# A change to a kernel

A Trainium2 kernel in raw Bass. Each change is traced through the code before it is run; then its result is given, and at the end why.

## The inputs

From the reference program:

~~~python
kernel_name = 'mk_gnn_resnorm_d1_gnn_r8_258065'
_drawn_inputs = setup_inputs
def setup_inputs(seed: int=0):
    np.random.seed(seed)
    _w = jnp.asarray
    def _rec_inputs():
        import jax
        import jax.numpy as jnp
        _gk = jax.random.key(seed)
        x = -0.0003713 + 1 * jax.random.normal(jax.random.fold_in(_gk, 1), (6250, 256), jnp.float32)
        src = jax.random.randint(jax.random.fold_in(_gk, 2), (100000,), 0, 6250, jnp.int32)
        dst = jax.random.randint(jax.random.fold_in(_gk, 3), (100000,), 0, 6250, jnp.int32)
        _o = jnp.argsort(dst, stable=True)
        src = src[_o]
        dst = dst[_o]
        edge_type_5 = jax.random.randint(jax.random.fold_in(_gk, 12), (100000,), 0, 5, jnp.int32)
        return (x, src, dst, edge_type_5)
    x, src, dst, edge_type_5 = _rec_inputs()
    def _L0_gnn_setup():
        import jax, jax.numpy as jnp
        import numpy as np
        N = 6250
        E = 100000
        IN = 256
        HEADS = 4
        OUT = 64
        R = 5
        HD = HEADS * OUT
        key = jax.random.key(seed)
        ks = jax.random.split(key, 10)
        x = jax.random.normal(ks[0], (N, IN), jnp.float32)
        src = jax.random.randint(ks[1], (E,), 0, N, jnp.int32)
        dst = jax.random.randint(ks[2], (E,), 0, N, jnp.int32)
        edge_index = jnp.stack([src, dst])
        edge_type = jax.random.randint(ks[3], (E,), 0, R, jnp.int32)
        wlim = float(np.sqrt(6.0 / (IN + HD)))
        blim = float(1.0 / np.sqrt(IN))
        Wq = jax.random.uniform(ks[4], (R, IN, HD), jnp.float32, -wlim, wlim)
        Wk = jax.random.uniform(ks[5], (R, IN, HD), jnp.float32, -wlim, wlim)
        Wv = jax.random.uniform(ks[6], (R, IN, HD), jnp.float32, -wlim, wlim)
        bq = jax.random.uniform(ks[7], (R, HD), jnp.float32, -blim, blim)
        bk = jax.random.uniform(ks[8], (R, HD), jnp.float32, -blim, blim)
        bv = jax.random.uniform(ks[9], (R, HD), jnp.float32, -blim, blim)
        bias = jnp.zeros((HD,), jnp.float32)
        return {'x': x, 'edge_index': edge_index, 'edge_type': edge_type, 'Wq': Wq, 'bq': bq, 'Wk': Wk, 'bk': bk, 'Wv': Wv, 'bv': bv, 'bias': bias}
    _L0_gnn_all = _L0_gnn_setup()
    _L0_gnn_in = {k: v for k, v in _L0_gnn_all.items() if k in ('Wq', 'bq', 'Wk', 'bk', 'Wv', 'bv', 'bias')}
    del _L0_gnn_all
    return {'x': x, 'src': src, 'dst': dst, 'edge_type_5': edge_type_5, 'L0_gnn_Wq': _L0_gnn_in['Wq'], 'L0_gnn_bq': _L0_gnn_in['bq'], 'L0_gnn_Wk': _L0_gnn_in['Wk'], 'L0_gnn_bk': _L0_gnn_in['bk'], 'L0_gnn_Wv': _L0_gnn_in['Wv'], 'L0_gnn_bv': _L0_gnn_in['bv'], 'L0_gnn_bias': _L0_gnn_in['bias']}
def setup_inputs(seed=0):
    import zlib
    import numpy as np
    out = dict(_drawn_inputs(seed))
    spreads = {'L0_gnn_bias': (0.0, 0.1)}
    factors = {'L0_gnn_bq': 3.653, 'L0_gnn_bk': 8.0}
    for name, (base, spread) in spreads.items():
        noise = np.random.default_rng([zlib.crc32(name.encode()), seed]).standard_normal(out[name].shape)
        drawn = base * np.exp(spread * noise) if base else spread * noise
        out[name] = jnp.asarray(drawn.astype(out[name].dtype))
    for name, factor in factors.items():
        out[name] = (out[name] * factor).astype(out[name].dtype)
    return out
~~~

## The kernel

This version passes the check below. Parts that the changes do not touch are left out, as marked.

~~~python
from contextlib import ExitStack
import concourse.bass as bass
from concourse import mybir
P = 128
def gnn_kernel(nc, x, src, dst, etype, Wq, bq, Wk, bk, Wv, bv, bias, out):
    f32, i32, u16, bf16 = mybir.dt.float32, mybir.dt.int32, mybir.dt.uint16, mybir.dt.bfloat16
    ALU, ACT, AX = mybir.AluOpType, mybir.ActivationFunctionType, mybir.AxisListType
    DVE, SPE = mybir.EngineType.DVE, mybir.EngineType.SP
    N, C = x.shape
    R = Wq.shape[0]
    H = 4
    D = C // H
    E = src.shape[0]
    KC = C // P
    NT = -(-N // P)
    LASTN = N - (NT - 1) * P
    SCALE = float(D) ** -0.5
    EPS = 1e-5
    BIG = 1.0e38
    UNITS = 3 * R
    QC = -(-R // 2)
    NOQ = NT * QC
    NO = NOQ + NT * R
    CH = 2 * C
    SRCS = 8192
    F = 1024
    FH = F // P
    T = 800
    FULL = E // T
    assert FULL * T == E and T + NT <= F and 96 < FULL <= P
    DUM = NT
    PAD = 1.9999998807907104
    HI = 8192
    DUMMY = R * SRCS
    G = 32
    NCK = -(-(E + P * NT) // (P * G))
    TT = NCK * G
    USED = -(-(E + P * NT) // P)
    SB = 4
    NSB = TT // SB
    PERC = G // SB
    LAG = 12
    KL = 5
    KS = 19
    KSTEP = next(k for k in range(1, KS) if k * KL % KS == 1)
    QS = 3
    W = P + 2
    ACCW = P * NT
    N0MAX = P * (NT - 1)
    assert TT - SB < USED <= TT
    RB = 32
    ROWS = -(-USED // FH)
    BLK = -(-(N * R + ROWS + ROWS * (RB - 1)) // (RB * P))
    NQ = BLK * RB
    EASE = 72
    assert F % RB == 0 and FH * P == F
    kv_tab = nc.dram_tensor("kv_tab", (R * N, 2 * C), f32).ap()
    q_tab = nc.dram_tensor("q_tab", (N * R, C), f32).ap()
    q_seg = nc.dram_tensor("q_seg", (NQ * P, C), f32).ap()
    seg_tab = nc.dram_tensor("seg_tab", (P * F // RB, RB), i32).ap()
    rel_tab = nc.dram_tensor("rel_tab", (P, F), bf16).ap()
    base_tab = nc.dram_tensor("base_tab", (P, FH), i32).ap()
# ... lines 63 to 66 left out
    NET = []
    TURNS = []
    cur = 1
    def add_layer(kind, dist):
        nonlocal cur
        NET.append((kind, dist, 0, cur))
        NET.append((kind, dist, 1, cur))
        cur = 1 - cur
# ... lines 75 to 94 left out
    OS = None
    for o in range(NO):
# ... lines 97 to 106 left out
        elif OS is None and pe_at >= sort_at + 100:
            OS = o
    OA = QC * (OS // QC + 1)
    OP = OS - 3
    assert OP not in turn_at and OP > max(turn_at)
    Z = NOQ - 3
    assert OS < OA < NOQ and Z + 15 + NCK + 4 < NO, Z
    ctx = ExitStack()
    with ctx:
        def sb(name, shape, dt=f32):
            return ctx.enter_context(nc.sbuf_tensor(name, shape, dt))
        def sem(name):
            return ctx.enter_context(nc.semaphore(name))
        ident = sb("ident", [P, P])
        iota_f = sb("iota_f", [P, W])
        eps_t = sb("eps_t", [P, 1])
        part_f = sb("part_f", [P, 1])
        kvidx = sb("kvidx", [P, TT], i32)
        base_row = sb("base_row", [1, TT], i32)
        n0i = sb("n0i", [1, TT], i32)
        reci = sb("reci", [1, 2 * NCK], i32)
        same = sb("same", [P, NCK - 1])
        nrel = sb("nrel", [P, TT])
        XF = sb("XF", [P, NCK, P + 1], bf16)
        PEN = sb("PEN", [P, P + 1], bf16)
        anyc = sb("anyc", [P, NCK, 4])
        recM = sb("recM", [P, 2, 32])
        recD = sb("recD", [P, 2, 32])
        recS = sb("recS", [P, 2, 32])
        recT = sb("recT", [P, 2, 2, 32])
        acc = sb("acc", [P, 2, ACCW])
        REGION = 34650
        region = sb("region", [P, REGION])
        top = 0
        def cut(words):
            nonlocal top
            top += words
            assert top <= REGION, top
            return region[:, top - words:top]
        w_sb = cut(KC * UNITS * C).rearrange("p (k u c) -> p k u c", k=KC, c=C)
        b_sb = cut(2 * R * C)
        b3 = cut(R * C // 2)[0:3].bitcast(bf16)
        XS = 4
        x_sb = cut(XS * C).rearrange("p (s c) -> p s c", s=XS)
        stage_q = cut(2 * R * C).rearrange("p (s w) -> p s w", s=2)
        PQ = 14
        pq = cut(PQ * C).rearrange("p (s c) -> p s c", s=PQ)
        stage = cut(2 * 2 * R * C).rearrange("p (s w) -> p s w", s=2)
        bq_sb = stage[:, 1, 0:R * C]
        keys = [cut(F), cut(F)]
        lof, real, segi_w, is_head, is_tail = cut(TT), cut(TT), cut(TT), cut(TT), cut(TT)
        segi = segi_w.bitcast(i32)
        src_i, dst_i, typ_i = lof.bitcast(i32)[:, 0:T], real.bitcast(i32)[:, 0:T], segi[:, 0:T]
        signs = cut(7 * P).rearrange("p (k n) -> p k n", k=7)
        bits_i = cut(8 * P).bitcast(i32).rearrange("p (k n) -> p k n", k=8)
        part_i = cut(2).bitcast(i32)
        odd = cut(1)
        dum_i = cut(DUM).bitcast(i32)
        segp = cut(TT + 1)
        sel0, selL, shiftm, wrapm = cut(P), cut(P), cut(P), cut(P)
        iota_i = cut(W).bitcast(i32)
# ... lines 168 to 174 left out
        other = keys[cur]
        nodef = other[:, 0:TT]
        XT = bits_i.rearrange("p k n -> p (k n)").bitcast(f32)[:, 0:TT + 1]
        n0f = signs.rearrange("p k n -> p (k n)")[0:1, 0:TT]
        pqf, st0, st1 = pq.rearrange("p s c -> p (s c)"), stage[:, 0, :], stage[:, 1, R * C:2 * R * C]
        rk, word, place = keys[cur], pqf[:, 0:F].bitcast(i32), pqf[:, F:2 * F].bitcast(i32)
# ... lines 181 to 189 left out
        RING = SB * KS * C
# ... lines 191 to 206 left out
        XQ = 8
# ... lines 208 to 228 left out
        sums = ctx.enter_context(nc.psum_tensor("sums", [P, 4, 512], f32))
        bank = [sums[:, i, :] for i in range(4)]
        pairs = ctx.enter_context(nc.psum_tensor("pairs", [P, 2, 512], f32))
        bank += [pairs[:, i, :] for i in range(2)]
        bank += [ctx.enter_context(nc.psum_tensor(f"bank{i}", [P, 512], f32)) for i in (6, 7)]
# ... lines 234 to 247 left out
        s_tabs, s_list, s_base = sem("s_tabs"), sem("s_list"), sem("s_base_row")
        s_pq = [sem(f"s_pq{i}") for i in range(PQ)]
        s_pqout = [sem(f"s_pqout{i}") for i in range(PQ)]
        s_kvout = [sem("s_kvout0"), sem("s_kvout1")]
        s_qout = [sem("s_qout0"), sem("s_qout1")]
# ... lines 253 to 257 left out
        s_got = [sem(f"s_got{i}") for i in range(KL)]
        s_gotq = [sem(f"s_gotq{i}") for i in range(QS)]
        s_rel = [sem(f"s_rel{i}") for i in range(QS)]
        s_oht, s_lift, s_mul, s_sc = sem("s_oht"), sem("s_lifted"), sem("s_mul"), sem("s_sc")
        s_ST, s_S, s_ends, s_rowT, s_row, s_cr, s_carT, s_car = (
            sem("s_ST"), sem("s_S"), sem("s_ends"), sem("s_rowT"), sem("s_row"), sem("s_cr"), sem("s_carT"), sem("s_car"))
        s_M, s_d, s_exp, s_D, s_al, s_aT, s_alT = (sem("s_M"), sem("s_d"), sem("s_exp"), sem("s_D"), sem("s_al"),
                                                    sem("s_aT"), sem("s_alT"))
        s_oh = sem("s_oh")
        s_pay, s_agg, s_acc, s_rec, s_recc = sem("s_pay"), sem("s_agg"), sem("s_acc"), sem("s_rec"), sem("s_recc")
        s_r1, s_r2, s_r3, s_r4, s_r5, s_r6, s_r7, s_r8, s_r9, s_r10 = (sem(f"s_rec_{n}") for n in (
            "turned", "picked", "spread", "diff", "exp", "scaled", "sum", "vturned", "v", "back"))
        s_racc = sem("s_rec_added")
        s_xf = [sem(f"s_xf{i}") for i in range(XQ)]
        s_xb, s_yp = sem("s_xb"), sem("s_yp")
        s_of = [sem(f"s_of{i}") for i in range(8)]
        s_y, s_var, s_std, s_norm, s_o = sem("s_y"), sem("s_var"), sem("s_std"), sem("s_norm"), sem("s_o")
        class Chain:
            def __init__(self, eng, sem):
                self.eng, self.sem, self.n = eng, sem, 0
            def go(self, ins):
                self.n += 1
                ins.then_inc(self.sem, 1)
            def join(self):
                self.eng.wait_ge(self.sem, self.n)
            def __call__(self, ins):
                self.go(ins)
                self.join()
        def chunk(o):
            if o < NOQ:
                c0 = (o % QC) * CH
                return o // QC, 2 * R * C + c0, min(CH, R * C - c0)
            return (o - NOQ) // R, (o - NOQ) % R * CH, CH
        def wait_evicted(eng, o):
            if o < OA:
                eng.wait_ge(s_evA, o + 1)
            else:
                eng.wait_ge(s_evD, o - OA + 1)
        def gathered(s):
            return 16 * SB * (s // KL + 1) - (16 * (TT - USED) if s == NSB - 1 else 0)
        def spot(s):
            return KSTEP * s % KS
        def piece(s):
            c, k = (s + 1) // PERC - 1, (s + 1) % PERC
            return (c, k) if 0 <= c < NCK else (0, PERC)
        def done_chunks(j):
            done = (j - EASE) * (NO - NOQ) // NQ
            return NOQ - OA + done if done > 0 else 0
        def wait_pq_out(eng):
            for i in range(PQ):
                eng.wait_ge(s_pqout[i], 16 * len(range(i, NQ, PQ)))
        def nodes(t):
            return P if t < NT - 1 else LASTN
        def group(g):
            assert NT % 4 == 1
            k = min(4, NT - 4 * g)
            return (P if 4 * g + k < NT else LASTN), 4 * (g % 2), k
        def parts(t):
            return ((0, P),) if t < NT - 1 else ((0, LASTN // 16 * 16), (LASTN // 16 * 16, LASTN))
        block = ctx.enter_context(nc.Block())
        @block.gpsimd
        def _(pool):
            c = Chain(pool, s_pool)
            def diagonal(t, base, step):
                c(nc.gpsimd.memset(t[:], 0.0))
                c(nc.gpsimd.affine_select(out=t[:], in_=t[:], compare_op=ALU.not_equal, fill=1.0,
                                          base=base, pattern=[[step, P]], channel_multiplier=1))
# ... lines 325 to 353 left out
            for b in range(BLK):
                pool.indirect_dma_start(seg_list[:, b * RB:(b + 1) * RB], None, seg_tab,
                                        bass.IndirectOffsetOnAxis(ap=blk_i[:, b:b + 1], axis=0)).then_inc(s_list, 16)
            pool.wait_ge(s_list, 16 * BLK)
            pool.wait_ge(s_qout[0], 16 * (NT // 2 + 2))
            pool.wait_ge(s_qout[1], 16 * (NT // 2))
            for j in range(NQ):
                if done_chunks(j) > 0:
                    pool.wait_ge(s_evD, done_chunks(j))
                if j >= PQ:
                    pool.wait_ge(s_pqout[j % PQ], 16 * (j // PQ))
                pool.indirect_dma_start(pq[:, j % PQ, :], None, q_tab,
                                        bass.IndirectOffsetOnAxis(ap=seg_list[:, j:j + 1], axis=0)
                                        ).then_inc(s_pq[j % PQ], 16)
            pool.wait_ge(s_ready, 1)
            for s in range(NSB):
                if s >= KS - KL:
                    pool.wait_ge(s_agg, SB * (s - KS + KL + 1))
                if s >= KL:
                    pool.wait_ge(s_mul, s - KL + 1)
# ... lines 374 to 388 left out
        def _(sp):
            def load_x(t):
                n = nodes(t)
                sp.dma_start(x_sb[0:n, t % XS, :], x[t * P:t * P + n, :]).then_inc(s_x[t % XS], 16)
# ... lines 393 to 409 left out
            def keep_queries(j):
                sp.wait_ge(s_pq[j % PQ], 16 * (j // PQ + 1))
                sp.dma_start(q_seg_rows[j // RB, j % RB], pq[:, j % PQ, :]).then_inc(s_pqout[j % PQ], 16)
            for t in range(NT):
                if t + XS < NT:
# ... lines 415 to 425 left out
            for s in range(NSB):
# ... lines 427 to 434 left out
                for i in range(SB):
                    sp.dma_start(qring[:, s % QS, i, :], q_seg[bass.ds(at[i], P), :]).then_inc(s_gotq[s % QS], 16)
            sp.wait_ge(s_lift, NSB)
            sp.dma_start(bias_sb[:], bias.rearrange("(o c) -> o c", o=1).broadcast_to([P, C])).then_inc(s_bias, 16)
            def load_xf(t):
                for lo, hi in parts(t):
                    sp.dma_start(xf[lo:hi, t % XQ, :], x[t * P + lo:t * P + hi, :]).then_inc(s_xf[t % XQ], 16)
# ... lines 442 to 455 left out
        def _(pe):
            pe.wait_ge(s_const, 1)
            def turn_x(t):
                n = nodes(t)
                pe.wait_ge(s_x[t % XS], 16 * (t // XS + 1))
                if t > 0:
                    pe.wait_ge(s_xTc, t)
                for k in range(KC):
                    done = nc.tensor.transpose(bank[4][:, k * P:k * P + n], x_sb[0:n, t % XS, k * P:(k + 1) * P],
                                               ident[0:n, 0:n])
                done.then_inc(s_xT, 1)
            def turn_keys(m):
                entry, kind, b = TURNS[m]
                pe.wait_ge(s_sort, entry)
                if m >= 2 and kind == "toT":
                    pe.wait_ge(s_back, m // 2)
                for half in (1, 0) if kind == "toR" else (0, 1):
                    for f in range(4):
                        fh = 4 * half + f
                        done = nc.tensor.transpose(bank[5 + half][:, f * P:(f + 1) * P],
                                                   keys[b][:, fh * P:(fh + 1) * P], ident[:])
                    done.then_inc(s_turn, 1)
            def prefix():
                pe.wait_ge(s_nblk, 1)
                nc.tensor.matmul(bank[7][:, 0:1], tri[:], nblk[:], start=True, stop=True)
                nc.tensor.matmul(bank[7][:, P:2 * P], nblk[:].broadcast_to([P, P]), tri[:], start=True, stop=True
                                 ).then_inc(s_prefix, 1)
            def cast_rows():
                pe.wait_ge(s_node, 1)
                nc.tensor.matmul(bank[5][:, 0:512], sel0[:], nodef[:, 0:512], start=True, stop=True)
                nc.tensor.matmul(bank[6][:, 0:TT - 512], sel0[:], nodef[:, 512:TT], start=True, stop=True)
                for u, (who, whose, first) in enumerate(((sel0, segp[:, 1:], 0), (selL, segp[:, 1:], G - 1),
                                                         (sel0, nodef, 0), (selL, nodef, G - 1))):
                    done = nc.tensor.matmul(bank[7][:, u * NCK:(u + 1) * NCK], who[:], whose[:, first:TT:G],
                                            start=True, stop=True)
                done.then_inc(s_cast, 1)
            def shift_rows():
                pe.wait_ge(s_castc, 1)
                for b, lo, hi in ((5, 0, 512), (6, 512, TT)):
                    nc.tensor.matmul(bank[b][:, 0:hi - lo], shiftm[:], segp[:, lo + 1:hi + 1], start=True, stop=False)
                    done = nc.tensor.matmul(bank[b][:, 0:hi - lo], wrapm[:], segp[:, lo:hi], start=False, stop=True)
                done.then_inc(s_shift, 1)
            def turn_same(k):
                pe.wait_ge(s_rep, k + 1)
                if k >= 2:
                    pe.wait_ge(s_X, k - 1)
                b = bank[5 + k % 2]
                nc.tensor.transpose(b[:, 0:P], by_head[:, k % 2, :], ident[:])
                nc.tensor.transpose(b[:, P:P + 1], by_head_next[:, k % 2, :], ident[0:1, 0:1]).then_inc(s_XR, 1)
# ... lines 505 to 538 left out
            def turn_rows(c, m):
                pe.wait_ge(s_ends, 2 * c + m + 1)
                for u, col in enumerate((ends[:, 0, P - 1:P], ends[:, 1, 0:1],
                                         anyc[:, c, 2 - 2 * m:3 - 2 * m], anyc[:, c, 3 - 2 * m:4 - 2 * m])):
                    done = nc.tensor.transpose(bank[7][0:1, u * P:(u + 1) * P], col, ident[:])
                done.then_inc(s_rowT, 1)
            def turn_carries(c, m):
                pe.wait_ge(s_cr, 2 * c + m + 1)
                nc.tensor.transpose(bank[7][:, 0:1], cfw[:, 0:P], ident[0:1, 0:1])
                nc.tensor.transpose(bank[7][:, 1:2], cbw[:, 1:P + 1], ident[0:1, 0:1]).then_inc(s_carT, 1)
            def weights_a(s):
                c, k = piece(s)
                if k == 1:
                    turn_rows(c, 0)
                if k == 3:
                    turn_carries(c, 1)
            def weights_b(s):
                c, k = piece(s)
                if k == 0:
                    pe.wait_ge(s_sc, s + 1)
                    nc.tensor.transpose(bank[6][:, 0:P], sc[:, c % 2, :, :].rearrange("p h g -> p (h g)"), ident[:]
                                        ).then_inc(s_ST, 1)
                if k == 1:
                    turn_carries(c, 0)
                if k == 2:
                    turn_rows(c, 1)
                if k == 3:
                    pe.wait_ge(s_al, c + 1)
                    nc.tensor.transpose(bank[6][:, P:2 * P], al[:], ident[:]).then_inc(s_aT, 1)
            def aggregate(q, tiles):
                if tiles[0] == 0:
                    pe.wait_ge(s_pay, q + 1)
                    pe.wait_ge(s_oh, q + 1)
                    if q > 0:
                        pe.wait_ge(s_acc, SB * q)
                        pe.wait_ge(s_rec, q)
                for i in tiles:
                    for h in range(2):
                        done = nc.tensor.matmul(bank[i][:, h * W:(h + 1) * W], ring_v[:, i, spot(q), h * P:(h + 1) * P],
                                                oneh[:, q % 2, i, :], start=True, stop=True)
                    done.then_inc(s_agg, 1)
            def lift(s):
                pe.wait_ge(s_gotq[s % QS], 16 * SB * (s // QS + 1))
                pe.wait_ge(s_oht, s + 1)
                if s > 0:
                    pe.wait_ge(s_mul, s)
                for i in range(SB):
                    done = nc.tensor.matmul(qk[:, i, :], oht[:, s % 2, i * P:(i + 1) * P], qring[:, s % QS, i, :],
                                            start=True, stop=True)
                done.then_inc(s_lift, 1)
            pe.wait_ge(s_ready, 1)
            for s in range(NSB + LAG):
                q = s - LAG + 1
                if s < NSB:
                    lift(s)
                weights_a(s)
                if 0 <= q < NSB:
                    aggregate(q, (0, 1))
                weights_b(s)
                if 0 <= q < NSB:
                    aggregate(q, (2, 3))
            pe.wait_ge(s_acc, TT)
            pe.wait_ge(s_recc, NCK)
            for u, t in enumerate((recM, recD, recS)):
                done = nc.tensor.transpose(bank[6][0:64, u * P:(u + 1) * P], t[:].rearrange("p s c -> p (s c)"), ident[:])
            done.then_inc(s_r1, 1)
            pe.wait_ge(s_r2, 1)
            for h in range(H):
                done = nc.tensor.transpose(bank[7][0:64, h * 64:(h + 1) * 64],
                                           M4[0:64, h:h + 1].broadcast_to([64, 64]), ident[0:64, 0:64])
            done.then_inc(s_r3, 1)
# ... lines 610 to 622 left out
            for t in range(NT):
# ... lines 624 to 627 left out
                for half in range(2):
                    done = nc.tensor.matmul(y[0:n, half * P:(half + 1) * P], acc[:, half, t * P:t * P + n], ident[:],
                                            start=True, stop=True)
                done.then_inc(s_yp, 1)
        @block.scalar
        def _(act):
# ... lines 634 to 639 left out
            def copy_xT(t):
                n = nodes(t)
                act.wait_ge(s_xT, t + 1)
                nc.scalar.copy(acc[:, :, t * P:t * P + n],
                               bank[4][:, 0:C].rearrange("p (k n) -> p k n", k=KC)[:, :, 0:n]).then_inc(s_xTc, 1)
            def evict(o):
                t, c0, w = chunk(o)
                n = nodes(t)
                if o < NOQ and o % QC == 0 and t >= 2:
                    act.wait_ge(s_qout[t % 2], 16 * (t // 2))
                if o >= NOQ and (o - NOQ) % R == 0 and t >= 2:
                    act.wait_ge(s_kvout[t % 2], 16 * (t // 2))
                act.wait_ge(s_proj, o + 1)
                to = stage_q[0:n, t % 2, c0 - 2 * R * C:c0 - 2 * R * C + w] if o < NOQ else stage[0:n, t % 2, c0:c0 + w]
                nc.scalar.copy(to, bank[o % 4][0:n, 0:w]).then_inc(s_evA, 1)
            def store_kv(t):
                last = NOQ + R * (t + 1) - 1
                if last - R + 1 < OA:
                    wait_evicted(act, min(last, OA - 1))
                if last >= OA:
                    wait_evicted(act, last)
                for lo, hi in parts(t):
                    act.dma_start(kv_rows[t * P + lo:t * P + hi, :, :],
                                  stage[lo:hi, t % 2, :].rearrange("p (r c) -> p r c", r=R)).then_inc(s_kvout[t % 2], 16)
            def repeat_heads(k):
                act.wait_ge(s_XT, 1)
                if k >= 2:
                    act.wait_ge(s_XR, k - 1)
                nc.scalar.copy(by_head_next[:, k % 2, :].rearrange("p (h g) -> p h g", h=H),
                               XT[0:1, k * G + 1:(k + 1) * G + 1].unsqueeze(1).broadcast_to([1, H, G]))
                nc.scalar.copy(by_head[:, k % 2, :].rearrange("p (h g) -> p h g", h=H),
                               XT[:, k * G:(k + 1) * G].unsqueeze(1).broadcast_to([P, H, G])).then_inc(s_rep, 1)
            copy_xT(0)
            for o in range(NO):
# ... lines 674 to 677 left out
                if o in turn_at and TURNS[turn_at[o]][1] == "toR":
                    m = turn_at[o]
                    act.wait_ge(s_turn, 2 * m + 1)
                    nc.scalar.copy(keys[1 - TURNS[m][2]][:, 512:1024], bank[6][:]).then_inc(s_back, 1)
                if Z + 13 <= o < Z + 13 + NCK:
                    k = o - Z - 13
                    act.wait_ge(s_XR, k + 1)
                    nc.scalar.copy(XF[:, k, :], bank[5 + k % 2][:, 0:P + 1]).then_inc(s_X, 1)
                if Z + 12 <= o < Z + 12 + NCK:
                    repeat_heads(o - Z - 12)
# ... lines 688 to 694 left out
            def move_rows(n):
                act.wait_ge(s_rowT, n)
                nc.scalar.copy(rows[:], bank[7][0:1, :].rearrange("p (d n) -> p d n", d=4)).then_inc(s_row, 1)
            def move_carries(n):
                act.wait_ge(s_carT, n)
                nc.scalar.copy(car[:], bank[7][:, 0:2]).then_inc(s_car, 1)
            def weights_a(s):
                c, k = piece(s)
                if k == 1:
                    move_rows(2 * c + 1)
                if k == 2:
                    act.wait_ge(s_d, c + 1)
                    nc.scalar.activation(x_ex[:], d_sb[:], ACT.Exp, scale=SCALE).then_inc(s_exp, 1)
                    nc.scalar.copy(recM[:, :, c], M_sb[:, 0:P:P - 1])
                if k == 3:
                    move_carries(2 * c + 2)
            def weights_b(s):
                c, k = piece(s)
                if k == 0:
                    act.wait_ge(s_ST, c + 1)
                    nc.scalar.copy(S_sb[:], bank[6][:, 0:P]).then_inc(s_S, 1)
                if k == 1:
                    move_carries(2 * c + 1)
                if k == 2:
                    move_rows(2 * c + 2)
                if k == 3:
                    act.wait_ge(s_D, c + 1)
                    nc.scalar.copy(recD[:, :, c], D_sb[:, 0:P:P - 1])
                    act.wait_ge(s_aT, c + 1)
                    nc.scalar.copy(alT[:], bank[6][:, P:2 * P].rearrange("p (h g) -> p h g", h=H)).then_inc(s_alT, 1)
            def payload(q, tiles):
                if tiles[0] == 0:
                    act.wait_ge(s_alT, q // PERC + 1)
                    act.wait_ge(s_got[q % KL], gathered(q))
                for i in tiles:
                    g = SB * (q % PERC) + i
                    for h in range(H):
                        done = nc.scalar.activation(ring_v[:, i, spot(q), h * D:(h + 1) * D],
                                                    ring_v[:, i, spot(q), h * D:(h + 1) * D], ACT.Copy,
                                                    scale=alT[:, h, g:g + 1])
                if tiles[-1] == SB - 1:
                    done.then_inc(s_pay, 1)
            act.wait_ge(s_ready, 1)
            for s in range(NSB + LAG):
                q = s - LAG + 1
                if 0 <= q < NSB:
                    payload(q, (0, 1))
                weights_a(s)
                if 0 <= q < NSB:
                    payload(q, (2, 3))
                weights_b(s)
            act.wait_ge(s_r4, 1)
            nc.scalar.activation(w4[0:64, :], d4[0:64, :], ACT.Exp, scale=SCALE).then_inc(s_r5, 1)
            def normalize(t):
                n = nodes(t)
                act.wait_ge(s_norm, t // 4 + 1)
                if t >= 8:
                    act.wait_ge(s_of[t % 8], 16 * (t // 8))
                nc.scalar.activation(of[0:n, t % 8, :], ys[0:n, t % 8, :], ACT.Identity,
                                     bias=shift[0:n, t % 8:t % 8 + 1], scale=rstd[0:n, t % 8:t % 8 + 1]
                                     ).then_inc(s_o, 1)
# ... lines 756 to 763 left out
        def _(dve):
# ... lines 765 to 775 left out
            dve.wait_ge(s_const, 1)
            c.go(nc.vector.tensor_scalar(first[:, T:T + DUM, 1], dum_i[:], float(HI), None, ALU.add))
            c(nc.vector.tensor_scalar(part_i[:, 1:2], part_i[:, 0:1], 1, None, ALU.bitwise_and))
            c.go(nc.vector.tensor_scalar(odd[:], part_i[:, 1:2], -2.0, 1.0, ALU.mult, ALU.add))
# ... lines 780 to 815 left out
            def indices(step):
# ... lines 817 to 834 left out
                if step == 4:
                    nc.vector.tensor_scalar(nodef[:], nodef[:], float(P * NT), None, ALU.min).then_inc(s_node, 1)
                    dve.wait_ge(s_node, 1)
                    c(nc.vector.tensor_scalar(n0i[:], nodef[0:1, :], float(N0MAX), None, ALU.min))
                rel = lof
                if step == 7:
# ... lines 841 to 847 left out
                    c.go(nc.vector.tensor_scalar(reci.rearrange("p (s c) -> p s c", s=2), both[0:1, 2:4, :],
                                                 float(ACCW - 2), None, ALU.min))
                    c(nc.vector.tensor_copy(same[:], both[:, 3, 0:NCK - 1]))
                    c.go(nc.vector.tensor_tensor(same[:], same[:], both[:, 2, 1:NCK], ALU.is_equal))
                    nc.vector.tensor_copy(recS[:, :, 0:NCK], both[:, 0:2, :]).then_inc(s_castc, 1)
                    dve.wait_ge(s_castc, 1)
                    c.join()
                seg3 = segp[:, 1:TT + 1].rearrange("p (c g) -> p c g", g=G)
                if step == 8:
                    head = recS[:, 0, 0:NCK].unsqueeze(2).broadcast_to([P, NCK, G])
                    c(nc.vector.tensor_tensor(is_head.rearrange("p (c g) -> p c g", g=G), seg3, head, ALU.is_equal))
                    c(nc.vector.tensor_tensor(is_head[:], is_head[:], real[:], ALU.mult))
                if step == 9:
                    tail = recS[:, 1, 0:NCK].unsqueeze(2).broadcast_to([P, NCK, G])
                    c(nc.vector.tensor_tensor(is_tail.rearrange("p (c g) -> p c g", g=G), seg3, tail, ALU.is_equal))
                    c(nc.vector.tensor_tensor(is_tail[:], is_tail[:], real[:], ALU.mult))
                if step == 10:
                    c(nc.vector.tensor_tensor(is_tail[:], is_tail[:], is_head[:], ALU.is_gt))
                    c(nc.vector.tensor_tensor(nrel[:, 0:NCK], recS[:, 0, 0:NCK], recS[:, 1, 0:NCK], ALU.not_equal))
                    c(nc.vector.scalar_tensor_tensor(out=recS[:, 1, 0:NCK], in0=recS[:, 1, 0:NCK], scalar=1.0,
                                                     in1=nrel[:, 0:NCK], op0=ALU.add, op1=ALU.mult))
                    c(nc.vector.tensor_scalar(recS[:, 1, 0:NCK], recS[:, 1, 0:NCK], -1.0, None, ALU.add))
                if step == 11:
                    dve.wait_ge(s_shift, 1)
                    c.go(nc.vector.tensor_tensor(XT[:, 0:512], segp[:, 1:513], bank[5][:], ALU.is_equal))
                    c(nc.vector.tensor_tensor(XT[:, 512:TT], segp[:, 513:TT + 1], bank[6][:, 0:TT - 512], ALU.is_equal))
                    nc.vector.memset(XT[0:1, 0:TT + 1:G], 0.0).then_inc(s_XT, 1)
                if step == 12:
                    c(nc.vector.tensor_tensor(real[:], real[:], is_head[:], ALU.subtract))
                    c(nc.vector.tensor_tensor(real[:], real[:], is_tail[:], ALU.subtract))
                if step == 13:
                    c(nc.vector.scalar_tensor_tensor(out=nrel[:], in0=rel[:], scalar=1.0, in1=real[:],
                                                     op0=ALU.subtract, op1=ALU.mult))
                    c(nc.vector.tensor_scalar(nrel[:], nrel[:], -1.0, -1.0, ALU.mult, ALU.add))
                if step == 14:
                    c(nc.vector.scalar_tensor_tensor(out=nrel[:], in0=is_head[:], scalar=float(P + 1), in1=nrel[:],
                                                     op0=ALU.mult, op1=ALU.add))
                    c(nc.vector.scalar_tensor_tensor(out=nrel[:], in0=is_tail[:], scalar=float(P + 2), in1=nrel[:],
                                                     op0=ALU.mult, op1=ALU.add))
                if step == 15 + NCK:
                    dve.wait_ge(s_X, NCK)
                    c.go(nc.vector.tensor_reduce(anyc[:, :, 0], XF[:, :, 0:P], AX.X, ALU.min))
                if step == 16 + NCK:
                    c(nc.vector.tensor_reduce(anyc[:, :, 1], XF[:, :, 1:P + 1], AX.X, ALU.min))
                    c(nc.vector.tensor_scalar(anyc[:, :, 2:4], anyc[:, :, 0:2], 1.0, BIG, ALU.subtract, ALU.mult))
            def ranks():
                lo = rk.bitcast(u16).rearrange("p (f z) -> p f z", z=2)[:, :, 0]
                c.go(nc.vector.tensor_scalar(seg_r[:], rk.bitcast(i32), 13, 0xFFFF,
                                             ALU.logical_shift_right, ALU.bitwise_and))
                c.go(nc.vector.tensor_scalar(cum[:], lo, float(DUMMY), None, ALU.is_lt))
                c.go(nc.vector.tensor_scalar(tri[:], iota_f[:, 0:P], part_f[:, 0:1], None, ALU.is_gt))
                c(nc.vector.memset(first_r[:, 0:1], 1.0))
# ... lines 900 to 903 left out
                c.go(nc.vector.tensor_scalar(base_l[:], cum[:, 0:F:P], 1.0, 0.0, ALU.subtract, ALU.max))
                c(nc.vector.tensor_scalar(cmp32[:], iota_f[:, 0:RB], float(RB), cum[:, F - 1:F], ALU.mult, ALU.is_lt))
                nc.vector.tensor_reduce(nblk[:], cmp32[:], AX.X, ALU.add).then_inc(s_nblk, 1)
                nc.vector.scalar_tensor_tensor(out=rel_b.rearrange("p (f n) -> p f n", n=P),
# ... lines 908 to 974 left out
            def turned_one_hot(s):
                dve.wait_ge(s_rel[s % QS], 16 * (s // QS + 1))
                if s >= 2:
                    dve.wait_ge(s_lift, s - 1)
                nc.vector.tensor_scalar(oht[:, s % 2, :], bcr[:, s % QS, :], part_f[:, 0:1], None, ALU.is_equal
                                        ).then_inc(s_oht, 1)
            def scores(s):
                dve.wait_ge(s_got[s % KL], gathered(s))
                dve.wait_ge(s_lift, s + 1)
                if s > 0:
                    dve.wait_ge(s_sc, s)
                nc.vector.tensor_tensor(prod, ring_k[:, :, spot(s), :], qk, ALU.mult).then_inc(s_mul, 1)
                dve.wait_ge(s_mul, s + 1)
                g = SB * (s % PERC)
                nc.vector.tensor_reduce(sc[:, (s // PERC) % 2, :, g:g + SB].rearrange("p h g -> p g h"),
                                        prod.rearrange("p i (h d) -> p i h d", h=H), AX.X, ALU.add).then_inc(s_sc, 1)
            def scans(to, data, flags, op, start):
                c.go(nc.vector.tensor_tensor_scan(to[:, 0, :], flags[:, 0:P], data[:], start[0], op[0], op[1]))
                return nc.vector.tensor_tensor_scan(to[:, 1, ::-1], flags[:, P:0:-1], data[:, ::-1], start[1],
                                                    op[0], op[1])
            def carries(k, m, op):
                dve.wait_ge(s_row, 2 * k + m + 1)
                c.go(nc.vector.tensor_tensor_scan(cfw[:, 1:P + 1], rows[:, 2, :], rows[:, 0, :], 0.0, op[0], op[1]))
                nc.vector.tensor_tensor_scan(cbw[:, P - 1::-1], rows[:, 3, ::-1], rows[:, 1, ::-1], 0.0, op[0], op[1]
                                             ).then_inc(s_cr, 1)
            peak, total = (ALU.add, ALU.max), (ALU.mult, ALU.add)
            def weights_a(s):
                k, age = piece(s)
                if age == 1:
                    c(nc.vector.tensor_scalar(PEN[:], XF[:, k, :], 1.0, BIG, ALU.subtract, ALU.mult))
                    dve.wait_ge(s_S, k + 1)
                    scans(ends, S_sb, PEN, peak, (-BIG, -BIG)).then_inc(s_ends, 1)
                if age == 2:
                    dve.wait_ge(s_car, 2 * k + 1)
                    c(scans(full, S_sb, PEN, peak, (car[:, 0:1], car[:, 1:2])))
                    c(nc.vector.tensor_tensor(M_sb[:], full[:, 0, :], full[:, 1, :], ALU.max))
                    nc.vector.tensor_tensor(d_sb[:], S_sb[:], M_sb[:], ALU.subtract).then_inc(s_d, 1)
                if age == 3:
                    carries(k, 1, total)
            def weights_b(s):
                k, age = piece(s)
                if age == 1:
                    carries(k, 0, peak)
                if age == 2:
                    dve.wait_ge(s_exp, k + 1)
                    scans(ends, x_ex, XF[:, k, :], total, (0.0, 0.0)).then_inc(s_ends, 1)
                if age == 3:
                    dve.wait_ge(s_car, 2 * k + 2)
                    c(scans(full, x_ex, XF[:, k, :], total, (car[:, 0:1], car[:, 1:2])))
                    c(nc.vector.tensor_tensor(D_sb[:], full[:, 0, :], full[:, 1, :], ALU.add))
                    nc.vector.tensor_tensor(D_sb[:], D_sb[:], x_ex[:], ALU.subtract).then_inc(s_D, 1)
                    dve.wait_ge(s_D, k + 1)
                    c(nc.vector.reciprocal(al[:], D_sb[:]))
                    nc.vector.tensor_tensor(al[:], al[:], x_ex[:], ALU.mult).then_inc(s_al, 1)
            def one_hot(q):
                for i in range(SB):
                    t = q * SB + i
                    done = nc.vector.tensor_scalar(oneh[:, q % 2, i, :], iota_f[:], nrel[:, t:t + 1], None, ALU.is_equal)
                done.then_inc(s_oh, 1)
            def accumulate(q):
                _, at = nc.values_load_multi_w_load_instructions(
                    n0i[0:1, q * SB:(q + 1) * SB], engines=[DVE], min_val=0, max_val=N0MAX,
                    skip_runtime_bounds_check_because="the program limits them")
                for i in range(SB):
                    t = q * SB + i
                    dve.wait_ge(s_agg, t + 1)
                    if t > 0:
                        dve.wait_ge(s_acc, t)
                    nc.vector.tensor_tensor(acc[:, :, bass.ds(at[i], P)], acc[:, :, bass.ds(at[i], P)],
                                            bank[i][:, 0:2 * W].rearrange("p (h n) -> p h n", h=2)[:, :, 0:P], ALU.add
                                            ).then_inc(s_acc, 1)
                nc.vector.tensor_reduce(recP[:, q % PERC, :].rearrange("p (h r) -> p h r", h=2),
                                        sums[:, :, 0:2 * W].rearrange("p i (h n) -> p h n i", h=2)[:, :, P:W, :],
                                        AX.X, ALU.add).then_inc(s_rec, 1)
                if q % PERC == PERC - 1:
                    dve.wait_ge(s_rec, q + 1)
                    nc.vector.tensor_reduce(recT[:, :, :, q // PERC],
                                            recP.rearrange("p s (h r) -> p h r s", h=2), AX.X, ALU.add
                                            ).then_inc(s_recc, 1)
            PART = 784
            for s in range(NSB + LAG):
                q = s - LAG + 1
                if s < ACCW // PART:
                    c(nc.vector.memset(acc[:, :, s * PART:(s + 1) * PART], 0.0))
                if s == 0:
                    turned_one_hot(0)
                if s + 1 < NSB:
                    turned_one_hot(s + 1)
                if 0 <= q < NSB:
                    one_hot(q)
                weights_a(s)
                if q > 0:
                    accumulate(q - 1)
                weights_b(s)
                if s < NSB:
                    scores(s)
            dve.wait_ge(s_agg, TT)
            dve.wait_ge(s_r1, 1)
            turned = bank[6]
            for to, u in ((M4, 0), (D4, 1)):
                pick = turned[0:64, u * P:(u + 1) * P].rearrange("r (h g) -> r h g", h=H)
                c.go(nc.vector.tensor_copy(to[0:32, :], pick[0:32, :, 0]))
                c.go(nc.vector.tensor_copy(to[32:64, :], pick[32:64, :, G - 1]))
            c.join()
            nc.vector.tensor_copy(segc[0:64, :], turned[0:64, 2 * P:2 * P + 1]).then_inc(s_r2, 1)
            dve.wait_ge(s_r2, 1)
# ... lines 1081 to 1104 left out
            c(nc.vector.tensor_tensor(pairV[:, :, 0, 0:NCK - 1], tails, pairV[:, :, 0, 0:NCK - 1], ALU.add))
            def add_record(j, at, width, values):
                if j > 0:
                    dve.wait_ge(s_racc, j)
                nc.vector.tensor_tensor(acc[:, :, bass.ds(at, width)], acc[:, :, bass.ds(at, width)], values, ALU.add
                                        ).then_inc(s_racc, 1)
# ... lines 1111 to 1125 left out
            def moments(t):
                n = nodes(t)
                dve.wait_ge(s_yp, t + 1)
                dve.wait_ge(s_xb, t + 1)
                if t >= 8:
                    dve.wait_ge(s_o, t - 7)
                nc.vector.tensor_tensor(ys[0:n, t % 8, :], bank[t % 4][0:n, 0:C], xf[0:n, t % XQ, :], ALU.add
                                        ).then_inc(s_y, 1)
                dve.wait_ge(s_y, t + 1)
                c(nc.vector.bn_stats(stats[0:n, t % 2, :], ys[0:n, t % 8, :]))
                nc.vector.bn_aggr(mv[0:n, t % 8, :], stats[0:n, t % 2, :]).then_inc(s_var, 1)
            def scale(g):
                n, lo, k = group(g)
                dve.wait_ge(s_var, 4 * g + k)
                dve.wait_ge(s_std, g + 1)
                c(nc.vector.reciprocal(rstd[0:n, lo:lo + k], std[0:n, lo:lo + k]))
                nc.vector.scalar_tensor_tensor(out=shift[0:n, lo:lo + k], in0=mv[0:n, lo:lo + k, 0], scalar=-1.0,
                                               in1=rstd[0:n, lo:lo + k], op0=ALU.mult, op1=ALU.mult).then_inc(s_norm, 1)
# ... lines 1144 to 1148 left out
_INS = ["x", "src", "dst", "edge_type_5", "L0_gnn_Wq", "L0_gnn_bq", "L0_gnn_Wk", "L0_gnn_bk", "L0_gnn_Wv",
        "L0_gnn_bv", "L0_gnn_bias"]
def kernel(**inputs):
    import numpy as np
    import concourse.bacc as bacc
    from concourse.bass_utils import run_bass_kernel_spmd as run
    nc = bacc.Bacc("TRN2", target_bir_lowering=False, num_devices=1)
    arrays = {f"in_{n}": np.ascontiguousarray(inputs[n]) for n in _INS}
    args = [nc.dram_tensor(n, a.shape, mybir.dt.from_np(a.dtype), kind="ExternalInput").ap()
            for n, a in arrays.items()]
    out = nc.dram_tensor("out_0", inputs["x"].shape, mybir.dt.float32, kind="ExternalOutput").ap()
    gnn_kernel(nc, *args, out)
    return run(nc, [arrays], core_ids=[0]).results[0]["out_0"]
~~~

## The check

Each version is built for the chip and then run in the instruction-level simulator with its race detector on. The run must end, and the outputs must be finite and agree with the reference within bounds. A version can fail by a data race, a semaphore race, a deadlock, NaN or inf, wrong values, a read of memory that it has not written, or a refusal by the build. The simulator fills memory that was never written with NaN and refuses most reads of bytes that still belong to an earlier tile.

## Change 1, to the kernel above

~~~diff
--- before.py
+++ after.py
@@ -5,7 +5,7 @@
 def gnn_kernel(nc, x, src, dst, etype, Wq, bq, Wk, bk, Wv, bv, bias, out):
     f32, i32, u16, bf16 = mybir.dt.float32, mybir.dt.int32, mybir.dt.uint16, mybir.dt.bfloat16
     ALU, ACT, AX = mybir.AluOpType, mybir.ActivationFunctionType, mybir.AxisListType
-    DVE, SPE = mybir.EngineType.DVE, mybir.EngineType.SP
+    DVE, SPE, ACTE = mybir.EngineType.DVE, mybir.EngineType.SP, mybir.EngineType.Activation
     N, C = x.shape
     R = Wq.shape[0]
     H = 4
@@ -44,9 +44,9 @@
     KS = 19
     KSTEP = next(k for k in range(1, KS) if k * KL % KS == 1)
     QS = 3
-    W = P + 2
+    W = P + 3
     ACCW = P * NT
-    N0MAX = P * (NT - 1)
+    N0MAX = P * NT
     assert TT - SB < USED <= TT
     RB = 32
     ROWS = -(-USED // FH)
@@ -134,8 +134,8 @@
         recD = sb("recD", [P, 2, 32])
         recS = sb("recS", [P, 2, 32])
         recT = sb("recT", [P, 2, 2, 32])
-        acc = sb("acc", [P, 2, ACCW])
-        REGION = 34650
+        acc = sb("acc", [P, 2, N0MAX + P + 1])
+        REGION = 34394
         region = sb("region", [P, REGION])
         top = 0
         def cut(words):
@@ -149,7 +149,7 @@
         XS = 4
         x_sb = cut(XS * C).rearrange("p (s c) -> p s c", s=XS)
         stage_q = cut(2 * R * C).rearrange("p (s w) -> p s w", s=2)
-        PQ = 14
+        PQ = 13
         pq = cut(PQ * C).rearrange("p (s c) -> p s c", s=PQ)
         stage = cut(2 * 2 * R * C).rearrange("p (s w) -> p s w", s=2)
         bq_sb = stage[:, 1, 0:R * C]
@@ -264,6 +264,7 @@
         s_M, s_d, s_exp, s_D, s_al, s_aT, s_alT = (sem("s_M"), sem("s_d"), sem("s_exp"), sem("s_D"), sem("s_al"),
                                                     sem("s_aT"), sem("s_alT"))
         s_oh = sem("s_oh")
+        s_placed = sem("s_placed")
         s_pay, s_agg, s_acc, s_rec, s_recc = sem("s_pay"), sem("s_agg"), sem("s_acc"), sem("s_rec"), sem("s_recc")
         s_r1, s_r2, s_r3, s_r4, s_r5, s_r6, s_r7, s_r8, s_r9, s_r10 = (sem(f"s_rec_{n}") for n in (
             "turned", "picked", "spread", "diff", "exp", "scaled", "sum", "vturned", "v", "back"))
@@ -570,6 +571,7 @@
                     pe.wait_ge(s_pay, q + 1)
                     pe.wait_ge(s_oh, q + 1)
                     if q > 0:
+                        pe.wait_ge(s_placed, SB * q)
                         pe.wait_ge(s_acc, SB * q)
                         pe.wait_ge(s_rec, q)
                 for i in tiles:
@@ -597,6 +599,7 @@
                 weights_b(s)
                 if 0 <= q < NSB:
                     aggregate(q, (2, 3))
+            pe.wait_ge(s_placed, TT)
             pe.wait_ge(s_acc, TT)
             pe.wait_ge(s_recc, NCK)
             for u, t in enumerate((recM, recD, recS)):
@@ -734,6 +737,18 @@
                                                     scale=alT[:, h, g:g + 1])
                 if tiles[-1] == SB - 1:
                     done.then_inc(s_pay, 1)
+            def place_windows(q):
+                _, at = nc.values_load_multi_w_load_instructions(
+                    n0i[0:1, q * SB:(q + 1) * SB], engines=[ACTE], min_val=0, max_val=N0MAX,
+                    skip_runtime_bounds_check_because="the program limits them")
+                for i in range(SB):
+                    t = q * SB + i
+                    act.wait_ge(s_agg, t + 1)
+                    if t > 0:
+                        act.wait_ge(s_placed, t)
+                    nc.scalar.copy(acc[:, :, bass.ds(at[i] + 1, P)],
+                                   bank[i][:, 0:2 * W].rearrange("p (h n) -> p h n", h=2)[:, :, 1:P + 1]
+                                   ).then_inc(s_placed, 1)
             act.wait_ge(s_ready, 1)
             for s in range(NSB + LAG):
                 q = s - LAG + 1
@@ -742,6 +757,8 @@
                 weights_a(s)
                 if 0 <= q < NSB:
                     payload(q, (2, 3))
+                if q > 0:
+                    place_windows(q - 1)
                 weights_b(s)
             act.wait_ge(s_r4, 1)
             nc.scalar.activation(w4[0:64, :], d4[0:64, :], ACT.Exp, scale=SCALE).then_inc(s_r5, 1)
@@ -880,9 +897,9 @@
                                                      op0=ALU.subtract, op1=ALU.mult))
                     c(nc.vector.tensor_scalar(nrel[:], nrel[:], -1.0, -1.0, ALU.mult, ALU.add))
                 if step == 14:
-                    c(nc.vector.scalar_tensor_tensor(out=nrel[:], in0=is_head[:], scalar=float(P + 1), in1=nrel[:],
+                    c(nc.vector.scalar_tensor_tensor(out=nrel[:], in0=is_head[:], scalar=float(P + 2), in1=nrel[:],
                                                      op0=ALU.mult, op1=ALU.add))
-                    c(nc.vector.scalar_tensor_tensor(out=nrel[:], in0=is_tail[:], scalar=float(P + 2), in1=nrel[:],
+                    c(nc.vector.scalar_tensor_tensor(out=nrel[:], in0=is_tail[:], scalar=float(P + 3), in1=nrel[:],
                                                      op0=ALU.mult, op1=ALU.add))
                 if step == 15 + NCK:
                     dve.wait_ge(s_X, NCK)
@@ -1039,23 +1056,23 @@
                     t = q * SB + i
                     dve.wait_ge(s_agg, t + 1)
                     if t > 0:
+                        dve.wait_ge(s_placed, t)
                         dve.wait_ge(s_acc, t)
-                    nc.vector.tensor_tensor(acc[:, :, bass.ds(at[i], P)], acc[:, :, bass.ds(at[i], P)],
-                                            bank[i][:, 0:2 * W].rearrange("p (h n) -> p h n", h=2)[:, :, 0:P], ALU.add
+                    nc.vector.tensor_tensor(acc[:, :, bass.ds(at[i], 1)], acc[:, :, bass.ds(at[i], 1)],
+                                            bank[i][:, 0:2 * W].rearrange("p (h n) -> p h n", h=2)[:, :, 0:1], ALU.add
                                             ).then_inc(s_acc, 1)
                 nc.vector.tensor_reduce(recP[:, q % PERC, :].rearrange("p (h r) -> p h r", h=2),
-                                        sums[:, :, 0:2 * W].rearrange("p i (h n) -> p h n i", h=2)[:, :, P:W, :],
+                                        sums[:, :, 0:2 * W].rearrange("p i (h n) -> p h n i", h=2)[:, :, P + 1:W, :],
                                         AX.X, ALU.add).then_inc(s_rec, 1)
                 if q % PERC == PERC - 1:
                     dve.wait_ge(s_rec, q + 1)
                     nc.vector.tensor_reduce(recT[:, :, :, q // PERC],
                                             recP.rearrange("p s (h r) -> p h r s", h=2), AX.X, ALU.add
                                             ).then_inc(s_recc, 1)
-            PART = 784
             for s in range(NSB + LAG):
                 q = s - LAG + 1
-                if s < ACCW // PART:
-                    c(nc.vector.memset(acc[:, :, s * PART:(s + 1) * PART], 0.0))
+                if s == 0:
+                    c(nc.vector.memset(acc[:, :, 0:1], 0.0))
                 if s == 0:
                     turned_one_hot(0)
                 if s + 1 < NSB:
@@ -1063,11 +1080,11 @@
                 if 0 <= q < NSB:
                     one_hot(q)
                 weights_a(s)
-                if q > 0:
-                    accumulate(q - 1)
                 weights_b(s)
                 if s < NSB:
                     scores(s)
+                if q > 0:
+                    accumulate(q - 1)
             dve.wait_ge(s_agg, TT)
             dve.wait_ge(s_r1, 1)
             turned = bank[6]
~~~

### Trace

1. The diff, hunk by hunk.
- Engine names: `ACTE` is added, for a register load on ScalarE.
- Constants: `W` 130 to 131; `N0MAX` 6144 to 6272 (`NT` = 49). These touch `iota_f`, `oneh`, the bank layout and the clamp of `n0i`.
- `acc` grows from [128, 2, 6272] to [128, 2, 6401]; `REGION` 34650 to 34394.
- `PQ` 14 to 13: `pq`, `s_pq`, `s_pqout`.
- New semaphore `s_placed`.
- PE `aggregate` waits `s_placed >= SB*q`; the PE tail waits `s_placed >= TT`.
- New ScalarE `place_windows(q)`: reads `bank[i]` columns 1..128 of each half, writes `acc` at `at[i]+1`, increments `s_placed`; called for `q - 1` before `weights_b(s)`.
- Step 14: head and tail scalars become `P + 2`, `P + 3`.
- DVE `accumulate`: waits `s_placed >= t`, adds only column 0, and the reduce reads `P + 1:W`.
- The memset of `acc` shrinks to column 0 at `s == 0`.
- `accumulate(q - 1)` moves after `scores(s)`.

2. Counts. `E + P*NT` = 106272; `NCK` = ceil(106272/4096) = 26; `TT` = 832; `USED` = ceil(830.25) = 831, which meets `828 < USED <= 832`; `NSB` = 208. The loop runs `s` = 0..219, `q = s - 11` reaches 208, so `place_windows(0..207)` runs and `s_placed` ends at 832 = `TT`. The PE tail wait can be met.

3. Space. `acc` grows by 2 × 129 × 4 = 1032 bytes a partition; `region` shrinks by 256 × 4 = 1024 bytes; net 8 bytes more. The cuts lose 256 words from `pq` and `iota_i` gains one. The remaining cuts are in left-out lines between 168 and 228, so the total of the cuts cannot be formed.

4. Bank geometry. Each matmul writes `bank[i][:, h * W:(h + 1) * W]`, up to column 262 of 512, inside one bank. Heads land at -1 + 130 = 129 and tails at 130, which are the columns `P + 1:W`. The window reaches `at + 1 + 128` = 6401 at `at` = 6272, exactly the new width of `acc`. Banks 0 to 3 are the slices `sums[:, i, :]`, and `bank[i]` and `sums` name the same bytes.

5. Do ScalarE and DVE read one PSUM bank at the same time? The ScalarE copy of tile `t` waits:
`act.wait_ge(s_agg, t + 1)` and `act.wait_ge(s_placed, t)`.
The DVE add of tile `t` waits:
`dve.wait_ge(s_agg, t + 1)`, `dve.wait_ge(s_placed, t)`, `dve.wait_ge(s_acc, t)`.
- `t` = 0, bank 0: both engines wait only for `s_agg >= 1`. ScalarE reads columns 1..128 and 132..259; DVE reads columns 0 and 131.
- `t` = 1, bank 1: DVE needs `s_placed >= 1`, which is the copy of tile 0, out of bank 0. The copy of tile 1 is released by the same value.
- `t` = 401, bank 1: DVE needs `s_placed >= 401`, the copies of tiles 0..400; the copy of tile 401 is not among them.
- `t` = 831, bank 3: `s_placed >= 831`, again one short of that tile's own copy.
`place_windows` has no wait on `s_acc` or `s_rec`, so no direct edge exists in either direction.

6. Does another chain order the pair? Both calls for `q - 1` = 0 sit at `s` = 12, where `piece(12)` gives `c` = 0, `k` = 13 % 8 = 5. At `k` = 5 the weight functions issue nothing on any engine. Before `accumulate(0)` DVE runs `scores(12)`, which waits on `s_got`, `s_lift >= 13`, `s_sc` and `s_mul`. `lift(12)` on PE precedes `aggregate(1, (0, 1))` and so precedes the wait `s_placed >= 4`. The last ScalarE event that PE has seen before `lift(12)` is `s_pay >= 1`, from `payload(0)` at `s` = 11, earlier than `place_windows(0)`. DVE therefore learns nothing of the copy of tile 0. In the other direction ScalarE waits on `s_alT`, `s_got[1]` and `s_agg`. The gather for `q` = 1 and `aggregate(0)` depend on no DVE work of trip 12. The two reads of bank 0, on all 128 partitions, are unordered. The Trainium skill, page "PSUM — Partial Sum Buffer", states that two engines on one bank and quadrant at once collide, a ScalarE read with a VectorE read included, even at disjoint columns, and that readers then get wrong data. This is a bank conflict that nothing orders, from tile 0 on.

7. The reduce after the four adds reads `sums[:, :, 0:2 * W]`, banks 0 to 3. At `q` = 0 the last wait on ScalarE was `s_placed >= 3`, so the copies from banks 0, 1 and 2 are complete, and the copy from bank 3 may be in flight. A second unordered pair stands on bank 3 in every group.

8. The bytes of `acc`. Tile `t` copies to `at+1..at+128` and adds at `at`. The add of tile `t` reads a column inside an earlier window, and `s_placed >= t` closes that. Can a later copy cover the column of an earlier add? The copy of tile `t+1` starts at `at[t+1] + 1`; with `at` non-decreasing it lies above `at[t]`. The copy of tile `t` against the add of tile `t+1` is closed by `s_placed >= t + 1`. `dst` is sorted, yet the lines that form `nodef` are left out, so monotony is not shown here. Successive ScalarE windows overlap and are chained by `act.wait_ge(s_placed, t)`. The offsets are registers in both engines.

9. The removed memset. It carried only the chain's own joins on DVE. `acc` was written earlier by `copy_xT` with transposed `x`, over columns 0..6249, so a column that no window covers keeps finite stale data. Column 0 is zeroed at `s == 0` and joined before any add. Whether every node column is covered depends on `indices`, left out. The new columns 6272..6400: an add at `at` = 6272 reads a column written only if an earlier window began at 6144 or later, which would matter at the last tiles alone.

10. The new read of `n0i` on ScalarE. DVE writes it at step 4 under `c(...)`; ScalarE reads after `act.wait_ge(s_ready, 1)`. The line that increments `s_ready` is left out.

11. PE overwriting banks 0 to 3. `aggregate(1, (0, 1))` waits `s_placed >= 4`, `s_acc >= 4`, `s_rec >= 1`, so both readers are complete before the new writes.

12. A cycle? PE at trip `s` needs `place_windows(q - 1)` and `accumulate(q - 1)` of trip `s` before `aggregate(q)`. ScalarE reaches its call after `weights_a(s)`, which at `k` = 1 and `k` = 3 needs `turn_rows` and `turn_carries` from PE's `weights_a(s)`, issued before the wait, and at `k` = 2 `s_d` from DVE's `weights_a(s)`, issued before `accumulate`. DVE now reaches `accumulate` after `weights_b(s)`: at age 1 it needs `s_row` from ScalarE's `weights_a`; at age 2 `s_exp`, likewise; at age 3 `s_car >= 2k + 2` from ScalarE's `weights_a`. `scores(s)` needs `lift(s)`, issued earlier, and a gather that waits `s_agg >= 4*(s - 13)`, already reached. DVE's `s_placed` waits are fed by a call placed before ScalarE's `weights_b(s)`. Each wait is fed by work issued ahead of it.

13. Forecast. The build-time space totals are open but move by only a few bytes. The first fault to be met is the unordered pair on bank 0 at `s` = 12: ScalarE's copy and DVE's column add, both released by `s_agg >= 1` alone. The missing edge is there on every schedule and recurs for each tile and for the reduce on bank 3. Stale or unwritten columns of `acc` are only possible and come later. The version is expected to fail with a PSUM bank conflict, a data race.

Verdict before the run: it fails with a data race (chance of passing: 7 in 100).

### Result

The version failed with a data race.

~~~text
PsumBankConflict: PSUM bank conflict (core 0): DVE READ(sums) and the earlier Activation READ(sums) both use PSUM bank 0, partitions 0-31, and nothing orders them: the earlier instruction is Activation instruction #388 and engine DVE is only synchronized with Activation instructions through #371.
Prior Instruction I-19385 : ACT TensorCopy out=[dt.float32@acc_set:R[Activation_tmp_19390][[12802, 128], [6401, 2], [1, 128]]] in=[dt.float32@sums_set+1:[[2048, 128], [131, 2], [1, 128]]]  update:S[s_placed]++1
Current Instruction I-34526 : DVE TensorTensor out=[dt.float32@acc_set:R[DVE_tmp_34529][[12802, 128], [6401, 2]]] in=[dt.float32@acc_set:R[DVE_tmp_34529][[12802, 128], [6401, 2]], dt.float32@sums_set:[[2048, 128], [131, 2]]] op=AluOpType.add  update:S[s_acc]++1
~~~

## Trying a fix

Steps 5 and 7 already found this fault. The message's Activation `TensorCopy` (`s_placed`) and DVE `TensorTensor` (`s_acc`) read bank 0 of `sums`; DVE knows Activation only through #371, short of #388. One repair is to make each add wait for its own copy, which also covers bank 3 before the reduce.

~~~diff
--- before.py
+++ after.py
@@ -1056,6 +1056,6 @@
                     t = q * SB + i
                     dve.wait_ge(s_agg, t + 1)
+                    dve.wait_ge(s_placed, t + 1)
                     if t > 0:
-                        dve.wait_ge(s_placed, t)
                         dve.wait_ge(s_acc, t)
                     nc.vector.tensor_tensor(acc[:, :, bass.ds(at[i], 1)], acc[:, :, bass.ds(at[i], 1)],
~~~

Each add now follows its own copy, and the last wait of a group, `4*q + 4`, covers the reduce. Copies do not wait for adds, so no cycle forms; 832 increments meet the last wait. With sorted nodes a later copy starts above the column of every earlier add. The risk left is that order and the coverage of `acc`, including column 6272, both resting on left-out lines of `indices`, and wrong values that the conflict hid. Chance of passing: 82 in 100.

The patched version passed the check.

The run confirms that the added edge clears the message and that no cycle or further fault shows in the simulator; the patched version was not run on a chip. The patch cures the fault and gives up the overlap of a tile's own copy with its add and, on bank 3, with the group's reduce. "Copies do not wait for adds" is false across groups: PE's `aggregate` waits `s_acc >= SB*q` before the matmuls whose `s_agg` releases those copies. No cycle follows from that.

## Why change 1 failed

The deciding rule is in the Trainium skill, page "PSUM — Partial Sum Buffer": two engines on one bank and quadrant at once collide, read against read included, even at disjoint columns. That page states that a chip raises `PSUM_COLLISION` and colliding readers mostly get wrong data, so on a chip the results could be wrong (not run). Before the change only DVE read these sums, so no second reader had to be ordered.

The trace in hindsight. The forecast was right. Step 5 decided it, and step 6 ruled out an indirect chain. Two slips are found. Step 3's net of 8 bytes counts only `acc` and `region` and leaves out `iota_f`, printed as `sb("iota_f", [P, W])`, which gains 4 bytes more. Step 9's "finite stale data" holds only for columns 0 to 6249: `copy_xT` does not write columns 6250 to 6271, which the removed memset had zeroed, so the doubt about unwritten memory begins at column 6250 and not at 6272. The verdict rests on neither. The result settles step 3: the build accepted the space. The patched version's pass shows that the doubts of steps 8, 9 and 10, which rested on left-out lines (`nodef`, column coverage, `s_ready`), and the cycle looked for in step 12 raise no failure in the simulator. The bank 3 pair of step 7 follows from the code; the message does not report it, and no run tested it as a separate fault.

To carry over. When a change splits the evacuation of one PSUM bank between ScalarE and DVE, check, wherever the two share a quadrant, that one reader's wait value counts the other's instruction on that same bank, or that another chain of waits orders the pair, at the first trip too: a wait for `t` where `t + 1` is needed orders only the copies of the earlier tiles, not the tile's own. Disjoint columns and read-only access give no protection.
